# A change to a kernel

A Trainium2 kernel in raw Bass for eight cores. Each change is traced through the code before it is run; then its result is given, and at the end why.

## The inputs

From the reference program:

~~~python
kernel_name = 'mk_seq_preln_d1_jaxref_1024_ed0070'
def setup_inputs(seed: int = 0):
    np.random.seed(seed)
    _w = jnp.asarray
    def _L0_attn_setup():
        import jax, jax.numpy as jnp
        import numpy as np
        NUM_HEADS = 16
        USE_MASKING = True
        NEG_INF = -1000000000.0
        key = jax.random.key(seed)
        k1, k2 = jax.random.split(key)
        B, S, D = (2, 2048, 1024)
        x = jax.random.normal(k1, (B, S, D), dtype=jnp.float32)
        qkv_weights = jax.random.normal(k2, (D, 3 * D), dtype=jnp.float32) * (1.0 / np.sqrt(D))
        return {'x': x, 'qkv_weights': qkv_weights}
    _L0_attn_in = _L0_attn_setup()
    def _L0_ffn_setup():
        import jax, jax.numpy as jnp
        import numpy as np
        B, S, H = (2, 1024, 1024)
        DFF = 2048
        E = 8
        TOPK = 2
        def _expert_ffn(x, w1, b1, w2, b2, wg, bg, w3, b3):
            x1 = jnp.einsum('bsh,hf->bsf', x, w1) + b1
            x2 = jnp.einsum('bsh,hf->bsf', x, w2) + b2
            z = x1 * x2
            s = jax.nn.silu(jnp.einsum('bsf,fg->bsg', z, wg) + bg)
            return jnp.einsum('bsg,gh->bsh', s, w3) + b3
        key = jax.random.key(seed)
        ks = jax.random.split(key, 12)
        sc = 0.02
        return {'x': jax.random.normal(ks[0], (B, S, H), jnp.float32), 'gate_w': jax.random.normal(ks[1], (H, E), jnp.float32) * sc, 'gate_b': jnp.zeros((E,), jnp.float32), 'w1': jax.random.normal(ks[2], (E, H, DFF), jnp.float32) * sc, 'b1': jnp.zeros((E, DFF), jnp.float32), 'w2': jax.random.normal(ks[3], (E, H, DFF), jnp.float32) * sc, 'b2': jnp.zeros((E, DFF), jnp.float32), 'wg': jax.random.normal(ks[4], (E, DFF, DFF), jnp.float32) * sc, 'bg': jnp.zeros((E, DFF), jnp.float32), 'w3': jax.random.normal(ks[5], (E, DFF, H), jnp.float32) * sc, 'b3': jnp.zeros((E, H), jnp.float32)}
    _L0_ffn_in = _L0_ffn_setup()
    _d = {
        "L0_attn_x": _L0_attn_in["x"],
        "L0_attn_qkv_weights": _L0_attn_in["qkv_weights"],
        "L0_ffn_gate_w": _L0_ffn_in["gate_w"],
        "L0_ffn_gate_b": _L0_ffn_in["gate_b"],
        "L0_ffn_w1": _L0_ffn_in["w1"],
        "L0_ffn_b1": _L0_ffn_in["b1"],
        "L0_ffn_w2": _L0_ffn_in["w2"],
        "L0_ffn_b2": _L0_ffn_in["b2"],
        "L0_ffn_wg": _L0_ffn_in["wg"],
        "L0_ffn_bg": _L0_ffn_in["bg"],
        "L0_ffn_w3": _L0_ffn_in["w3"],
        "L0_ffn_b3": _L0_ffn_in["b3"],
    }
    _x0 = _d["L0_attn_x"]
    _d["L0_attn_x"] = jax.random.normal(jax.random.fold_in(jax.random.key(seed), 1), (4, 4096, 1024), dtype=_x0.dtype)
    del _x0
    return _d
~~~

## The kernel

This version passes the check below. Parts that the changes do not touch are left out, as marked.

~~~python
import numpy as np
import ml_dtypes
import collections
from contextlib import ExitStack
import concourse.bass as bass
import concourse.mybir as mybir
from concourse.bass_utils import run_bass_kernel_spmd
F32 = mybir.dt.float32
BF16 = mybir.dt.bfloat16
I32 = mybir.dt.int32
AF = mybir.ActivationFunctionType
ALU = mybir.AluOpType
AX = mybir.AxisListType
B, S, D = 4, 4096, 1024
NH, DH = 16, 64
E, DFF = 8, 2048
NT = 16
NT_SEQ = 32
HC = 8
FC = DFF // 128
GC = DFF // 128
NEG = -1.0e9
NHP = NH // 2
NPB = 6
PLAG = 3
def attention_order():
    ev = []
    def put(time, kind, hp, a, h=0, b=0):
        ev.append((time, len(ev), kind, hp, a, h, b))
# ... lines 30 to 62 left out
    order, ring, count = [], [None] * 3, collections.Counter()
    n = 0
    for _, _, kind, hp, a, h, b in ev:
        slot = before = None
# ... lines 67 to 74 left out
ORDER = attention_order()
TAKEN = {"K": "a_k", "Q": "a_q", "V": "v_v", "M": "v_m", "T": "v_t", "S": "a_p", "X": "v_x"}
TB = 256
NTT = TB // 128
CAP = 2048 // TB
NBLK = 4096 // TB + E - 1
NDYN = NBLK - E
NFIRST = 33
NCH = 20
CHUNK = 4096
CST = {}
_o = 0
for _n, _w in (("iota8", 8), ("kT", CAP), ("tri", 64), ("ib", NDYN), ("b1", E), ("icp", NCH), ("pcol", 1)):
    CST[_n] = (_o, _o + _w)
    _o += _w
NCST = _o
SEMS = (
# ... lines 92 to 97 left out
    "p_a2", "p_a", "a_x2", "v_z", "p_b", "a_s", "p_c", "v_y", "v_out",
)
def build_program():
    nc = bass.Bass("TRN2", target_bir_lowering=False)
    din = {}
    din["x_seq"] = nc.dram_tensor("x_seq", [NT_SEQ, 128, D], F32, kind="ExternalInput").ap()
    din["wq"] = nc.dram_tensor("wq", [NHP * 128, D], F32, kind="ExternalInput").ap()
    din["wk"] = nc.dram_tensor("wk", [NHP // 2 * 128, 2 * D], F32, kind="ExternalInput").ap()
    din["wv"] = nc.dram_tensor("wv", [NHP // 2 * 128, 2 * D], F32, kind="ExternalInput").ap()
    din["gate_w"] = nc.dram_tensor("gate_w", [D, E], F32, kind="ExternalInput").ap()
    din["gate_b"] = nc.dram_tensor("gate_b", [1, E], F32, kind="ExternalInput").ap()
    din["wtab"] = nc.dram_tensor("wtab", [E * NCH * 128, CHUNK], F32, kind="ExternalInput").ap()
    din["btab"] = nc.dram_tensor("btab", [E * 128, 48], F32, kind="ExternalInput").ap()
    din["b3"] = nc.dram_tensor("b3", [E, D], F32, kind="ExternalInput").ap()
    din["cst"] = nc.dram_tensor("cst", [128, NCST], F32, kind="ExternalInput").ap()
    din["cbf"] = nc.dram_tensor("cbf", [128, 7 * 128], BF16, kind="ExternalInput").ap()
    din["ident_f"] = nc.dram_tensor("ident_f", [128, 128], F32, kind="ExternalInput").ap()
    out_hbm = nc.dram_tensor("out", [NT, 128, D], F32, kind="ExternalOutput").ap()
    scr = {}
    scr["wq"] = nc.dram_tensor("scr_wq", [NHP * 128, D], BF16, kind="Internal").ap()
    scr["wk"] = nc.dram_tensor("scr_wk", [NHP // 2 * 128, 2 * D], BF16, kind="Internal").ap()
    scr["wv"] = nc.dram_tensor("scr_wv", [NHP // 2 * 128, 2 * D], BF16, kind="Internal").ap()
    scr["att"] = nc.dram_tensor("scr_att", [NT, 128, D], F32, kind="Internal").ap()
    scr["w"] = nc.dram_tensor("scr_w", [(E - 1) * NCH * 128, CHUNK], BF16, kind="Internal").ap()
    scr["b3"] = nc.dram_tensor("scr_b3", [E, D], BF16, kind="Internal").ap()
    scr["x2"] = nc.dram_tensor("scr_x2", [NT, 128, D], F32, kind="Internal").ap()
    scr["xd"] = nc.dram_tensor("scr_xd", [NBLK * TB, D], BF16, kind="Internal").ap()
    scr["y"] = nc.dram_tensor("scr_y", [NBLK * TB, D], F32, kind="Internal").ap()
    with ExitStack() as ctx:
        sb = lambda n, s_, dt: ctx.enter_context(nc.sbuf_tensor(n, s_, dt))
        sm = {n: ctx.enter_context(nc.semaphore(n)) for n in SEMS}
        xst_sem = [ctx.enter_context(nc.semaphore(f"q_xst{j}")) for j in range(8)]
        wq_sem, wk_sem, wv_sem = (ctx.enter_context(nc.semaphore(f"q_w{j}")) for j in "qkv")
        qs_sem = [ctx.enter_context(nc.semaphore(f"q_qs{j}")) for j in range(2)]
        att_sem = [ctx.enter_context(nc.semaphore(f"q_att{j}")) for j in range(4)]
        xo_sem = [ctx.enter_context(nc.semaphore(f"q_xo{j}")) for j in range(NT // 4)]
        w_sem = [ctx.enter_context(nc.semaphore(f"g_w{c}")) for c in range(NCH)]
        ws_sem = [ctx.enter_context(nc.semaphore(f"q_ws{c}")) for c in range(NCH)]
        bs_sem = [ctx.enter_context(nc.semaphore(f"q_bs{j}")) for j in range(2)]
        b_sem = [ctx.enter_context(nc.semaphore(f"g_b{j}")) for j in range(2)]
        b3_sem = [ctx.enter_context(nc.semaphore(f"g_b3{j}")) for j in range(2)]
        y_sem = [ctx.enter_context(nc.semaphore(f"q_y{j}")) for j in range(2 * NTT)]
        x2l_sem = [ctx.enter_context(nc.semaphore(f"q_x2l{j}")) for j in range(4)]
        ga_sem = [ctx.enter_context(nc.semaphore(f"g_ga{j}")) for j in range(4)]
        gb_sem = [ctx.enter_context(nc.semaphore(f"g_gb{j}")) for j in range(4)]
        st_sem = [ctx.enter_context(nc.semaphore(f"q_st{j}")) for j in range(4)]
        cbf = sb("cbf_sb", [128, 7 * 128], BF16)
        tri_sb, ident_bf, sel = (cbf[:, k * 128:(k + 1) * 128] for k in range(3))
# ... lines 146 to 151 left out
        tw = sb("tw", [128, 2 * NT], F32)
        dst1 = sb("dst1", [128, NT], I32)
        dst2 = sb("dst2", [128, NT], I32)
# ... lines 155 to 158 left out
        asb = lambda n, s_, dt: actx.enter_context(nc.sbuf_tensor(n, s_, dt))
        aps = lambda n, s_, dt: actx.enter_context(nc.psum_tensor(n, s_, dt))
# ... lines 161 to 167 left out
        zero_sb = asb("zero_sb", [128, D], BF16)
        with ExitStack() as lctx:
            lsb = lambda n, s_, dt: lctx.enter_context(nc.sbuf_tensor(n, s_, dt))
# ... lines 171 to 175 left out
            psTR = [lctx.enter_context(nc.psum_tensor(f"psTR{j}", [128, 1024], BF16)) for j in range(4)]
        kT = [asb(f"kT{j}", [128, S], BF16) for j in range(4)]
# ... lines 178 to 186 left out
        ring = [aps(f"ring{j}", [128, 1024], F32) for j in range(3)]
        acc = aps("acc", [128, 1024], F32)
        actx.close()
        with ExitStack() as l2ctx:
            l2sb = lambda n, s_, dt: l2ctx.enter_context(nc.sbuf_tensor(n, s_, dt))
            l2ps = lambda n, s_, dt: l2ctx.enter_context(nc.psum_tensor(n, s_, dt))
            junk2 = l2sb("junk2", [128, D], BF16)
            xn2 = l2sb("xn2", [128, NT * D], BF16)
            xn2T = [l2sb(f"xn2T{j}", [128, HC * 128], BF16) for j in range(2)]
            x2 = l2sb("x2", [128, NT * D], F32)
# ... lines 197 to 217 left out
        fsb = lambda n, s_, dt: ctx.enter_context(nc.sbuf_tensor(n, s_, dt))
        xrow = fsb("xrow", [128, NTT * D], BF16)
# ... lines 220 to 223 left out
        y_sb = fsb("y_sb", [128, NTT * D], F32)
        bias = [fsb(f"bias{j}", [128, 48], F32) for j in range(2)]
        b3r = [fsb(f"b3r{j}", [2, D], BF16) for j in range(2)]
        with ExitStack() as wctx:
            wbuf = [wctx.enter_context(nc.sbuf_tensor(f"wbuf{c}", [128, CHUNK], BF16)) for c in range(NCH)]
        psA1 = [ctx.enter_context(nc.psum_tensor(f"psA1{j}", [128, 512], F32)) for j in range(2)]
        psA2 = [ctx.enter_context(nc.psum_tensor(f"psA2{j}", [128, 512], F32)) for j in range(2)]
        psB = [ctx.enter_context(nc.psum_tensor(f"psB{j}", [128, 512], F32)) for j in range(2)]
        psC = [ctx.enter_context(nc.psum_tensor(f"psC{j}", [128, 512], F32)) for j in range(2)]
        xo = [fsb(f"xo{j}", [128, D], F32) for j in range(4)]
        ya = [fsb(f"ya{j}", [128, D], F32) for j in range(4)]
        yb = [fsb(f"yb{j}", [128, D], F32) for j in range(4)]
        def cc(name):
            return cst[:, CST[name][0]:CST[name][1]]
        def te(buf):
            return buf[:, :].rearrange("p (t e) -> p t e", e=E)
        def per_tile(ap):
            return ap.rearrange("p (t o) -> p t o", o=1).broadcast_to([128, NT, E])
        def per_expert(ap, n):
            return ap.rearrange("p (o e) -> p o e", o=1).broadcast_to([128, n, E])
        def sync_program(q):
            q.dma_start(out=cbf[:, :], in_=din["cbf"]).then_inc(sm["q_const"], 16)
            q.dma_start(out=cst[:, :], in_=din["cst"]).then_inc(sm["q_const"], 16)
            q.dma_start(out=ident_f[:, :], in_=din["ident_f"]).then_inc(sm["q_const"], 16)
            for n in range(NT_SEQ):
                if n >= 8:
                    q.wait_ge(sm["a_xn"], n - 7)
                q.dma_start(out=xst[n % 8][:, :], in_=din["x_seq"][n]).then_inc(xst_sem[n % 8], 16)
            def load_q(hp):
                q.dma_start(out=wq_sl[:, :], in_=scr["wq"][hp * 128:(hp + 1) * 128, :]).then_inc(wq_sem, 16)
            def load_k(p2):
                q.dma_start(out=wk_sl[:, :], in_=scr["wk"][p2 * 128:(p2 + 1) * 128, :]).then_inc(wk_sem, 16)
            def load_v(p2):
                q.dma_start(out=wv_sl[:, :], in_=scr["wv"][p2 * 128:(p2 + 1) * 128, :]).then_inc(wv_sem, 16)
            def swap_q(hp):
                q.wait_ge(sm["a_q"], 4 * (hp + 1))
                buf = qT[hp % 2]
                for k in range(2):
                    q.dma_start(out=buf[64 * k:64 * k + 64, 2048:4096],
                                in_=buf[64 - 64 * k:128 - 64 * k, 0:2048]).then_inc(qs_sem[hp % 2], 16)
            def store_att(hp):
                for g in range(4):
                    n = hp * 4 + g
                    q.wait_ge(sm["v_x"], 2 * n + 2)
                    q.dma_start(out=scr["att"][4 * g:4 * g + 4, :, hp * 128:(hp + 1) * 128].rearrange("a p d -> p a d"),
                                in_=att[n % 4][:, :].rearrange("p (a d) -> p a d", a=4)).then_inc(att_sem[n % 4], 16)
# ... lines 270 to 285 left out
            store_att(NHP - 1)
            q.wait_ge(sm["q_zero"], 16)
            for j in range(4):
                q.wait_ge(att_sem[j], 16 * NHP)
            for i in range(NT):
                q.dma_start(out=x2[:, i * D:(i + 1) * D], in_=din["x_seq"][2 * i]).then_inc(xo_sem[i // 4], 16)
                q.dma_start(out=atl[i][:, :], in_=scr["att"][i]).then_inc(xo_sem[i // 4], 16)
            for i in range(NT):
                q.wait_ge(sm["v_add"], i + 1)
                q.dma_start(out=scr["x2"][i], in_=x2[:, i * D:(i + 1) * D]).then_inc(sm["q_x2d"], 16)
            q.wait_ge(sm["g_xd"], 32 * 16)
            q.wait_ge(sm["q_x2d"], 16 * NT)
            def load_biases(e):
                q.dma_start(out=bias[e % 2][:, :], in_=din["btab"][e * 128:(e + 1) * 128, :]).then_inc(bs_sem[e % 2], 16)
                q.dma_start(out=b3r[e % 2][0:1, :], in_=scr["b3"][e:e + 1, :]).then_inc(bs_sem[e % 2], 16)
            def load_piece(e, c):
                q.wait_ge(sm["g_cast"], 16 * (5 * e + c // 4 + 2))
                r = (e * NCH + c) * 128
                q.dma_start(out=wbuf[c][:, :], in_=scr["w"][r:r + 128, :]).then_inc(ws_sem[c], 16)
            def store_y(b, m):
                hh, tt = m // NTT, m % NTT
                q.wait_ge(sm["v_y"], b * 2 * NTT + m + 1)
                r = b * TB + tt * 128
                q.dma_start(out=scr["y"][r:r + 128, hh * 512:(hh + 1) * 512],
                            in_=y_sb[:, tt * D + hh * 512:tt * D + (hh + 1) * 512]).then_inc(y_sem[m], 16)
# ... lines 311 to 313 left out
            for b in range(NBLK):
                if b + 1 < E:
                    if b:
                        q.wait_ge(sm["a_s"], GC * b)
                        q.wait_ge(sm["v_z"], FC * b)
                        q.wait_ge(sm["p_c"], 2 * NTT * b)
                    load_biases(b + 1)
                if b + 1 < E - 1:
                    for c in range(16):
                        if c < 8:
                            q.wait_ge(sm["p_a"], FC * b + 4 * (c // 2) + 4)
                        else:
                            q.wait_ge(sm["p_b"], GC * b + 2 * (c - 8) + 2)
                        load_piece(b + 1, c)
                for hh in range(2):
                    for tt in range(NTT):
                        store_y(b, hh * NTT + tt)
                    if b + 1 < E - 1:
                        for c in (16 + 2 * hh, 17 + 2 * hh):
                            q.wait_ge(sm["p_c"], 2 * NTT * b + NTT * (hh + 1))
                            load_piece(b + 1, c)
            q.wait_ge(sm["p_c"], NBLK * 2 * NTT)
            for i in range(NT + 2):
                if i < NT:
                    j = i % 4
                    if i >= 4:
                        q.wait_ge(st_sem[j], 16 * (i // 4))
                    q.dma_start(out=xo[j][:, :], in_=scr["x2"][i]).then_inc(x2l_sem[j], 16)
                if i >= 2:
                    n = i - 2
                    q.wait_ge(sm["v_out"], n + 1)
                    q.dma_start(out=out_hbm[n], in_=xo[n % 4][:, :]).then_inc(st_sem[n % 4], 16)
            for j in range(4):
                q.wait_ge(st_sem[j], 16 * (NT // 4))
        def gpsimd_program(g):
# ... lines 349 to 351 left out
            g.dma_start(out=gw_sb[:, :].rearrange("p (c e) -> p c e", c=HC),
                        in_=din["gate_w"].rearrange("(c p) e -> p c e", p=128)).then_inc(sm["g_gate"], 16)
            g.memset(ones_sb[:, :], 1.0).then_inc(sm["g_ones"], 1)
            g.memset(zero_sb[:, :], 0.0).then_inc(sm["g_ones"], 1)
            for j in range(3):
# ... lines 357 to 359 left out
            for nm in ("wq", "wk", "wv"):
                g.dma_start(out=scr[nm][128:, :], in_=din[nm][128:, :]).then_inc(sm["g_qkv"], 16)
            g.wait_ge(sm["g_qkv"], 48)
            g.dma_start(out=scr["b3"], in_=din["b3"]).then_inc(sm["g_cast"], 16)
            rows = 4 * 128
            def cast(n):
                g.wait_ge(sm["g_cast"], 16 * (n + 1))
                g.dma_start(out=scr["w"][n * rows:(n + 1) * rows, :],
                            in_=din["wtab"][n * rows:(n + 1) * rows, :]).then_inc(sm["g_cast"], 16)
            def piece_free(b, c):
                if c < 8:
                    g.wait_ge(sm["p_a"], FC * (b - 1) + 4 * (c // 2) + 4)
                elif c < 16:
                    g.wait_ge(sm["p_b"], GC * (b - 1) + 2 * (c - 8) + 2)
                else:
                    g.wait_ge(sm["p_c"], 2 * NTT * (b - 1) + NTT * ((c - 16) // 2 + 1))
            for n in range(NFIRST):
                cast(n)
            g.wait_ge(sm["g_cast"], 16 * (NFIRST + 1))
            g.wait_ge(sm["q_zero"], 16)
            g.wait_ge(sm["a_xn"], NT_SEQ + NT)
            g.wait_ge(sm["v_idx"], 1)
            for i in range(NT):
                for dst in (dst1, dst2):
                    g.indirect_dma_start(out=scr["xd"], out_offset=bass.IndirectOffsetOnAxis(ap=dst[:, i:i + 1], axis=0),
                                         in_=xn2[:, i * D:(i + 1) * D], in_offset=None).then_inc(sm["g_xd"], 16)
            last_row = g.to_reg((E - 1) * NCH * 128 - 1)
            for n in range(NFIRST, (E - 1) * NCH // 4):
                cast(n)
# ... lines 389 to 392 left out
            g.wait_ge(sm["g_cast"], 16 * ((E - 1) * NCH // 4 + 1))
            for b in range(E, NBLK):
                j, d = b % 2, b - E
                g.wait_ge(sm["a_s"], GC * (b - 1))
                g.wait_ge(sm["v_z"], FC * (b - 1))
                g.wait_ge(sm["p_c"], 2 * NTT * (b - 1))
                g.indirect_dma_start(out=bias[j][:, :], out_offset=None, in_=din["btab"],
                                     in_offset=bass.IndirectOffsetOnAxis(ap=idxb[:, d:d + 1], axis=0)
# ... lines 401 to 411 left out
            g.wait_ge(sm["p_c"], NBLK * 2 * NTT)
            for m in range(2 * NTT):
                g.wait_ge(y_sem[m], 16 * NBLK)
            for i in range(NT):
                j = i % 4
                if i >= 4:
                    g.wait_ge(sm["v_out"], i - 3)
                g.indirect_dma_start(out=ya[j][:, :], out_offset=None, in_=scr["y"],
                                     in_offset=bass.IndirectOffsetOnAxis(ap=dst1[:, i:i + 1], axis=0)
                                     ).then_inc(ga_sem[j], 16)
                g.indirect_dma_start(out=yb[j][:, :], out_offset=None, in_=scr["y"],
                                     in_offset=bass.IndirectOffsetOnAxis(ap=dst2[:, i:i + 1], axis=0)
                                     ).then_inc(gb_sem[j], 16)
        def tensor_program(t):
            t.wait_ge(sm["q_const"], 48)
            for n in range(NT_SEQ):
                t.wait_ge(sm["a_xn"], n + 1)
# ... lines 429 to 534 left out
            t.wait_ge(sm["g_gate"], 32)
            t.wait_ge(sm["g_ones"], 1)
            for i in range(NT):
                sl, n = i % 2, NT_SEQ + i
# ... lines 539 to 541 left out
                for hc in range(HC):
                    ins = t.transpose(psT2[sl][:, hc * 128:(hc + 1) * 128],
                                      xn2[:, i * D + hc * 128: i * D + (hc + 1) * 128], ident_bf)
# ... lines 545 to 562 left out
            def rows_back(b, tt):
                if tt == 0:
                    t.wait_ge(sm["q_xr"], 16 * (b + 1))
                if b >= 2:
                    t.wait_ge(sm["v_y"], (b - 1) * 2 * NTT)
                for hc in range(HC):
                    ins = t.transpose(psC[tt % 2][:, :].bitcast(BF16)[:, hc * 128:(hc + 1) * 128],
                                      xrow[:, tt * D + hc * 128: tt * D + (hc + 1) * 128], ident_bf)
                ins.then_inc(sm["p_xt"], 1)
            t.wait_ge(sm["v_idx"], 1)
            for tt in range(NTT):
                rows_back(0, tt)
            for b in range(NBLK):
                x = xT[b % 2]
                t.wait_ge(sm["v_xT2"], NTT * (b + 1))
                for f in range(FC):
# ... lines 579 to 582 left out
                    if m >= 2:
                        t.wait_ge(sm["v_z"], m - 1)
                    for ps, wb in ((psA2, wbuf[f // 4 * 2 + 1]), (psA1, wbuf[f // 4 * 2])):
                        for hc in range(HC):
# ... lines 587 to 612 left out
                for m in range(2 * NTT):
# ... lines 614 to 619 left out
                    for gc in range(GC):
# ... lines 621 to 623 left out
                        if m == 0:
                            t.wait_ge(sm["a_s"], b * GC + gc + 1)
                        ins = t.matmul(psC[m % 2][:, :], s_sb[:, gc * TB + tt * 128:gc * TB + (tt + 1) * 128],
                                       wbuf[16 + hh * 2 + gc // 8][:, (gc % 8) * 512:(gc % 8 + 1) * 512],
                                       start=False, stop=(gc == GC - 1))
                    ins.then_inc(sm["p_c"], 1)
        def vector_program(v):
            own = [0]
            def step(ins):
                ins.then_inc(sm["v_self"], 1)
                own[0] += 1
            def settle():
                v.wait_ge(sm["v_self"], own[0])
            def stats(n4):
                for k in range(4):
                    n = n4 * 4 + k
                    v.wait_ge(xst_sem[n % 8], 16 * (n // 8 + 1))
                    for c in range(2):
                        step(v.bn_stats(bns[:, k * 12 + c * 6:k * 12 + c * 6 + 6],
                                        xst[n % 8][:, c * 512:(c + 1) * 512]))
                settle()
                for k in range(4):
                    step(v.bn_aggr(mv[n4 % 2][:, 2 * k:2 * k + 2], bns[:, k * 12:k * 12 + 12]))
                settle()
                v.tensor_scalar(sd1[n4 % 2][:, 0:4], mv[n4 % 2][:, :].rearrange("p (k o) -> p k o", o=2)[:, :, 1],
                                1.0e-5, None, ALU.add).then_inc(sm["v_var"], 1)
            def scales(n4):
                v.wait_ge(sm["a_sd"], n4 + 1)
                step(v.reciprocal(sd1[n4 % 2][:, 4:8], sd1[n4 % 2][:, 0:4]))
                settle()
                v.scalar_tensor_tensor(sd1[n4 % 2][:, 8:12],
                                       mv[n4 % 2][:, :].rearrange("p (k o) -> p k o", o=2)[:, :, 0], -1.0,
                                       sd1[n4 % 2][:, 4:8], ALU.mult, ALU.mult).then_inc(sm["v_nb"], 1)
            stats(0)
            for n4 in range(NT_SEQ // 4):
# ... lines 659 to 725 left out
            def residual(i4):
                v.wait_ge(xo_sem[i4], 8 * 16)
                for i in range(4 * i4, 4 * i4 + 4):
                    v.scalar_tensor_tensor(x2[:, i * D:(i + 1) * D], x2[:, i * D:(i + 1) * D], 1.0, atl[i][:, :],
                                           ALU.mult, ALU.add, accum_out=sm1[:, i:i + 1]).then_inc(sm["v_add"], 1)
            def col(k, i4):
                return st2[:, k * NT + 4 * i4:k * NT + 4 * i4 + 4]
# ... lines 733 to 764 left out
                step(v.scalar_tensor_tensor(te(cnd), te(oh), -8.0, per_expert(cc("iota8"), NT),
                                            ALU.mult, ALU.add))
# ... lines 767 to 782 left out
            step(v.tensor_tensor(te(pos), rank, per_expert(cc("b1"), NT), ALU.add))
# ... lines 784 to 804 left out
            step(v.tensor_tensor(base, base, cc("b1"), ALU.subtract))
# ... lines 806 to 815 left out
            step(v.tensor_scalar(idxb[:, :], eb[:, 0:NDYN], 128.0, cc("pcol"), ALU.mult, ALU.add))
# ... lines 817 to 834 left out
            v.tensor_copy(dst2[:, :], m2).then_inc(sm["v_idx"], 1)
            def rows_kept(b, tt):
                v.wait_ge(sm["p_xt"], b * NTT + tt + 1)
                v.tensor_copy(xT[b % 2][:, :].rearrange("p (c q2) -> p c q2", c=HC)[:, :, tt * 128:(tt + 1) * 128],
                              psC[tt % 2][:, :].bitcast(BF16).rearrange("p (c q2) -> p c q2", c=HC)
                              ).then_inc(sm["v_xT2"], 1)
            for tt in range(NTT):
                rows_kept(0, tt)
            for b in range(NBLK):
# ... lines 844 to 847 left out
                for f in range(FC):
                    m = b * FC + f
                    v.wait_ge(sm["p_a"], m + 1)
                    v.wait_ge(sm["a_x2"], m + 1)
                    v.scalar_tensor_tensor(z_sb[:, f * TB:(f + 1) * TB], psA1[f % 2][:, 0:TB],
                                           bias[b % 2][:, f:f + 1], x2t[f % 2][:, :],
                                           ALU.add, ALU.mult).then_inc(sm["v_z"], 1)
                if b + 1 < NBLK:
                    for tt in range(NTT):
                        rows_kept(b + 1, tt)
                for m in range(2 * NTT):
                    hh, tt = m // NTT, m % NTT
                    v.wait_ge(sm["p_c"], b * 2 * NTT + m + 1)
                    if b:
                        v.wait_ge(y_sem[m], 16 * b)
                    v.tensor_copy(y_sb[:, tt * D + hh * 512:tt * D + (hh + 1) * 512],
                                  psC[m % 2][:, :]).then_inc(sm["v_y"], 1)
            v.wait_ge(sm["a_sig"], 1)
            for i in range(NT):
                j = i % 4
                v.wait_ge(x2l_sem[j], 16 * (i // 4 + 1))
                v.wait_ge(ga_sem[j], 16 * (i // 4 + 1))
                step(v.scalar_tensor_tensor(xo[j][:, :], ya[j][:, :], tw[:, i:i + 1], xo[j][:, :],
                                            ALU.mult, ALU.add))
                settle()
                v.wait_ge(gb_sem[j], 16 * (i // 4 + 1))
                v.scalar_tensor_tensor(xo[j][:, :], yb[j][:, :], tw[:, NT + i:NT + i + 1], xo[j][:, :],
                                       ALU.mult, ALU.add).then_inc(sm["v_out"], 1)
        def scalar_program(a):
            def roots(n4, buf):
                a.wait_ge(sm["v_var"], n4 + 1)
                a.activation(buf, buf, AF.Sqrt).then_inc(sm["a_sd"], 1)
# ... lines 880 to 891 left out
            a.wait_ge(sm["g_ones"], 2)
            a.dma_start(out=scr["xd"].rearrange("(n p) d -> p n d", p=128),
                        in_=zero_sb[:, :].rearrange("p (o d) -> p o d", o=1).broadcast_to(
                            [128, NBLK * NTT, D])).then_inc(sm["q_zero"], 16)
# ... lines 896 to 928 left out
            def squares(i4):
                for i in range(4 * i4, 4 * i4 + 4):
                    a.wait_ge(sm["v_add"], i + 1)
                    if i:
                        a.wait_ge(sm["a_sq"], i)
                    a.activation(junk2[:, :], x2[:, i * D:(i + 1) * D], AF.Square,
                                 accum_out=sq1[:, i:i + 1]).then_inc(sm["a_sq"], 1)
            squares(0)
            for i4 in range(NT // 4):
                roots(NT_SEQ // 4 + i4, st2[:, 2 * NT + 4 * i4:2 * NT + 4 * i4 + 4])
                a.wait_ge(sm["v_nb"], NT_SEQ // 4 + i4 + 1)
                for i in range(4 * i4, 4 * i4 + 4):
                    a.activation(xn2[:, i * D:(i + 1) * D], x2[:, i * D:(i + 1) * D], AF.Identity,
# ... lines 942 to 945 left out
            a.wait_ge(sm["v_top"], 1)
            a.activation(tw[:, :], tw[:, :], AF.Sigmoid).then_inc(sm["a_sig"], 1)
            def load_rows(b):
                a.dma_start(out=xrow[:, :].rearrange("p (t d) -> p t d", t=NTT),
                            in_=scr["xd"][b * TB:(b + 1) * TB, :].rearrange("(t p) d -> p t d", p=128)
                            ).then_inc(sm["q_xr"], 16)
            a.wait_ge(sm["v_idx"], 1)
            a.wait_ge(sm["g_xd"], 32 * 16)
            a.wait_ge(sm["q_x2d"], 16 * NT)
            load_rows(0)
            for b in range(NBLK):
# ... lines 957 to 961 left out
                for f in range(FC):
                    m = b * FC + f
                    a.wait_ge(sm["p_a2"], m + 1)
                    if m >= 2:
                        a.wait_ge(sm["v_z"], m - 1)
                    a.activation(x2t[f % 2][:, :], psA2[f % 2][:, 0:TB], AF.Identity,
                                 bias=bs[:, 16 + f:17 + f]).then_inc(sm["a_x2"], 1)
                    if f == 1 and b + 1 < NBLK:
                        a.wait_ge(sm["p_xt"], NTT * (b + 1))
                        load_rows(b + 1)
                for gc in range(GC):
                    m = b * GC + gc
                    a.wait_ge(sm["p_b"], m + 1)
                    if gc == 0 and b:
                        a.wait_ge(sm["p_c"], 2 * NTT * b)
                    a.activation(s_sb[:, gc * TB:(gc + 1) * TB], psB[gc % 2][:, 0:TB], AF.Silu,
                                 bias=bs[:, 32 + gc:33 + gc]).then_inc(sm["a_s"], 1)
        with nc.Block() as block:
            block.sync(sync_program)
# ... lines 981 to 985 left out
_CACHE = {}
def _get_program():
    if "nc" not in _CACHE:
        _CACHE["nc"] = build_program()
    return _CACHE["nc"]
def kernel(**inputs):
# ... lines 992 to 1000 left out
    tok_of = [np.concatenate([b_of[p], 64 + b_of[p]]) for p in range(2)]
# ... lines 1002 to 1012 left out
    for nm, val in (("iota8", np.arange(E)), ("kT", TB * (1 + np.arange(CAP))), ("tri", np.triu(np.ones((E, E))).reshape(-1)),
                    ("ib", np.arange(NDYN)), ("b1", TB * np.arange(E)), ("icp", None), ("pcol", np.arange(128)[:, None])):
# ... lines 1015 to 1051 left out
    res = run_bass_kernel_spmd(nc, in_maps, core_ids=list(range(8)))
    out = np.empty((B, S, D), dtype=np.float32)
    ov = out.reshape(B, NT, 2, 128, D)
    for c in range(8):
        ov[c >> 1, :, c & 1][:, tok_of[c & 1]] = res.results[c]["out"]
    return out
~~~

## The check

Each version is built for the chip and then run in the instruction-level simulator with its race detector on. The run must end, and the outputs must be finite and agree with the reference within bounds. A version can fail by a data race, a semaphore race, a deadlock, NaN or inf, wrong values, a read of memory that it has not written, or a refusal by the build. The simulator fills memory that was never written with NaN and refuses most reads of bytes that still belong to an earlier tile. The race detector takes semaphore waits and drains, with what follows from them, as order. Queue order serves between TensorE's matmuls and transposes, except in the row-tile case below; on another engine it does not order a compute instruction's write after an earlier compute instruction's read, whatever the distance. It also counts as data races, when nothing orders them, two engines on one PSUM bank and 32-partition quadrant, reads included; two matmuls from different row tiles of one tiling mode into one bank and quadrant; and two Pool instructions in which different Q7 cores both read or both write the same 16 partitions, the cores being counted from each operand's start partition. A wait on an engine's compute instruction covers its earlier compute instructions. Most reads of SBUF or PSUM bytes last written under another tensor's name are refused, padding included.

## Change 1, to the kernel above

~~~diff
--- before.py
+++ after.py
@@ -84,10 +84,11 @@
 CHUNK = 4096
 CST = {}
 _o = 0
-for _n, _w in (("iota8", 8), ("kT", CAP), ("tri", 64), ("ib", NDYN), ("b1", E), ("icp", NCH), ("pcol", 1)):
+for _n, _w in (("iota8", 8), ("kT", CAP), ("tri", 64), ("ib", NDYN), ("b1", E), ("icp", NCH), ("pcol", 1), ("slot", NBLK * NTT)):
     CST[_n] = (_o, _o + _w)
     _o += _w
 NCST = _o
+DX = D + 8
 SEMS = (
     "g_wk0", "g_wq0", "g_wv0", "g_qkv", "g_gate", "g_ones", "g_vones", "q_const", "v_self",
     "v_var", "a_sd", "v_nb", "a_xn", "p_tr", "v_xT", "v_add", "a_sq",
@@ -95,7 +96,7 @@
     "p_s", "a_p", "p_pv", "a_oc", "p_x", "v_x",
     "q_x2d", "q_zero", "v_lg", "v_top", "a_sig", "v_oh", "p_rank", "v_idx",
     "g_xd", "q_xr", "p_xt", "v_xT2", "p_g", "g_cast",
-    "p_a2", "p_a", "a_x2", "v_z", "p_b", "a_s", "p_c", "v_y", "v_out",
+    "p_a2", "p_a", "a_x2", "v_z", "p_b", "a_s", "p_c", "v_y", "v_tok", "v_ext",
 )
 def build_program():
     nc = bass.Bass("TRN2", target_bir_lowering=False)
@@ -112,7 +113,7 @@
     din["cst"] = nc.dram_tensor("cst", [128, NCST], F32, kind="ExternalInput").ap()
     din["cbf"] = nc.dram_tensor("cbf", [128, 7 * 128], BF16, kind="ExternalInput").ap()
     din["ident_f"] = nc.dram_tensor("ident_f", [128, 128], F32, kind="ExternalInput").ap()
-    out_hbm = nc.dram_tensor("out", [NT, 128, D], F32, kind="ExternalOutput").ap()
+    out_hbm = nc.dram_tensor("out", [(NT + 1) * 128, D], F32, kind="ExternalOutput").ap()
     scr = {}
     scr["wq"] = nc.dram_tensor("scr_wq", [NHP * 128, D], BF16, kind="Internal").ap()
     scr["wk"] = nc.dram_tensor("scr_wk", [NHP // 2 * 128, 2 * D], BF16, kind="Internal").ap()
@@ -120,9 +121,7 @@
     scr["att"] = nc.dram_tensor("scr_att", [NT, 128, D], F32, kind="Internal").ap()
     scr["w"] = nc.dram_tensor("scr_w", [(E - 1) * NCH * 128, CHUNK], BF16, kind="Internal").ap()
     scr["b3"] = nc.dram_tensor("scr_b3", [E, D], BF16, kind="Internal").ap()
-    scr["x2"] = nc.dram_tensor("scr_x2", [NT, 128, D], F32, kind="Internal").ap()
-    scr["xd"] = nc.dram_tensor("scr_xd", [NBLK * TB, D], BF16, kind="Internal").ap()
-    scr["y"] = nc.dram_tensor("scr_y", [NBLK * TB, D], F32, kind="Internal").ap()
+    scr["xd"] = nc.dram_tensor("scr_xd", [NBLK * TB, DX // 2], F32, kind="Internal").ap()
     with ExitStack() as ctx:
         sb = lambda n, s_, dt: ctx.enter_context(nc.sbuf_tensor(n, s_, dt))
         sm = {n: ctx.enter_context(nc.semaphore(n)) for n in SEMS}
@@ -136,11 +135,7 @@
         bs_sem = [ctx.enter_context(nc.semaphore(f"q_bs{j}")) for j in range(2)]
         b_sem = [ctx.enter_context(nc.semaphore(f"g_b{j}")) for j in range(2)]
         b3_sem = [ctx.enter_context(nc.semaphore(f"g_b3{j}")) for j in range(2)]
-        y_sem = [ctx.enter_context(nc.semaphore(f"q_y{j}")) for j in range(2 * NTT)]
-        x2l_sem = [ctx.enter_context(nc.semaphore(f"q_x2l{j}")) for j in range(4)]
-        ga_sem = [ctx.enter_context(nc.semaphore(f"g_ga{j}")) for j in range(4)]
-        gb_sem = [ctx.enter_context(nc.semaphore(f"g_gb{j}")) for j in range(4)]
-        st_sem = [ctx.enter_context(nc.semaphore(f"q_st{j}")) for j in range(4)]
+        y_sem = [ctx.enter_context(nc.semaphore(f"g_y{j}")) for j in range(NTT)]
         cbf = sb("cbf_sb", [128, 7 * 128], BF16)
         tri_sb, ident_bf, sel = (cbf[:, k * 128:(k + 1) * 128] for k in range(3))
         mask_max = [cbf[:, 384 + k * 128:512 + k * 128] for k in range(2)]
@@ -165,7 +160,7 @@
         wk_sl = asb("wk_sl", [128, 2 * D], BF16)
         wv_sl = asb("wv_sl", [128, 2 * D], BF16)
         ident_f = asb("identf_sb", [128, 128], F32)
-        zero_sb = asb("zero_sb", [128, D], BF16)
+        zero_sb = asb("zero_sb", [128, DX // 2], F32)
         with ExitStack() as lctx:
             lsb = lambda n, s_, dt: lctx.enter_context(nc.sbuf_tensor(n, s_, dt))
             xst = [lsb(f"xst{j}", [128, D], F32) for j in range(8)]
@@ -191,7 +186,8 @@
             l2sb = lambda n, s_, dt: l2ctx.enter_context(nc.sbuf_tensor(n, s_, dt))
             l2ps = lambda n, s_, dt: l2ctx.enter_context(nc.psum_tensor(n, s_, dt))
             junk2 = l2sb("junk2", [128, D], BF16)
-            xn2 = l2sb("xn2", [128, NT * D], BF16)
+            xn2 = l2sb("xn2", [128, NT * DX // 2], F32)
+            xn2b = xn2[:, :].bitcast(BF16)
             xn2T = [l2sb(f"xn2T{j}", [128, HC * 128], BF16) for j in range(2)]
             x2 = l2sb("x2", [128, NT * D], F32)
             atl = [l2sb(f"atl{j}", [128, D], F32) for j in range(NT)]
@@ -216,11 +212,15 @@
             psR = l2ps("psR", [128, 512], F32)
             psN = l2ps("psN", [128, 512], F32)
         fsb = lambda n, s_, dt: ctx.enter_context(nc.sbuf_tensor(n, s_, dt))
-        xrow = fsb("xrow", [128, NTT * D], BF16)
+        xrow = fsb("xrow", [128, NTT * DX // 2], F32)
+        xrowb = xrow[:, :].bitcast(BF16)
         xT = [fsb(f"xT{j}", [128, HC * TB], BF16) for j in range(2)]
         z_sb = fsb("z_sb", [128, FC * TB], BF16)
         s_sb = fsb("s_sb", [128, GC * TB], BF16)
         x2t = [fsb(f"x2t{j}", [128, TB], BF16) for j in range(2)]
+        pick = [fsb(f"pick{j}", [128, NTT], F32) for j in range(4)]
+        wrow = [fsb(f"wrow{j}", [128, NTT], F32) for j in range(2)]
+        trow = [fsb(f"trow{j}", [128, NTT], I32) for j in range(2)]
         y_sb = fsb("y_sb", [128, NTT * D], F32)
         bias = [fsb(f"bias{j}", [128, 48], F32) for j in range(2)]
         b3r = [fsb(f"b3r{j}", [2, D], BF16) for j in range(2)]
@@ -230,9 +230,6 @@
         psA2 = [ctx.enter_context(nc.psum_tensor(f"psA2{j}", [128, 512], F32)) for j in range(2)]
         psB = [ctx.enter_context(nc.psum_tensor(f"psB{j}", [128, 512], F32)) for j in range(2)]
         psC = [ctx.enter_context(nc.psum_tensor(f"psC{j}", [128, 512], F32)) for j in range(2)]
-        xo = [fsb(f"xo{j}", [128, D], F32) for j in range(4)]
-        ya = [fsb(f"ya{j}", [128, D], F32) for j in range(4)]
-        yb = [fsb(f"yb{j}", [128, D], F32) for j in range(4)]
         def cc(name):
             return cst[:, CST[name][0]:CST[name][1]]
         def te(buf):
@@ -292,9 +289,10 @@
                 q.dma_start(out=atl[i][:, :], in_=scr["att"][i]).then_inc(xo_sem[i // 4], 16)
             for i in range(NT):
                 q.wait_ge(sm["v_add"], i + 1)
-                q.dma_start(out=scr["x2"][i], in_=x2[:, i * D:(i + 1) * D]).then_inc(sm["q_x2d"], 16)
+                q.dma_start(out=out_hbm[i * 128:(i + 1) * 128, :], in_=x2[:, i * D:(i + 1) * D]).then_inc(sm["q_x2d"], 16)
+            q.dma_start(out=out_hbm[NT * 128:, :], in_=x2[:, 0:D]).then_inc(sm["q_x2d"], 16)
             q.wait_ge(sm["g_xd"], 32 * 16)
-            q.wait_ge(sm["q_x2d"], 16 * NT)
+            q.wait_ge(sm["q_x2d"], 16 * (NT + 1))
             def load_biases(e):
                 q.dma_start(out=bias[e % 2][:, :], in_=din["btab"][e * 128:(e + 1) * 128, :]).then_inc(bs_sem[e % 2], 16)
                 q.dma_start(out=b3r[e % 2][0:1, :], in_=scr["b3"][e:e + 1, :]).then_inc(bs_sem[e % 2], 16)
@@ -302,16 +300,10 @@
                 q.wait_ge(sm["g_cast"], 16 * (5 * e + c // 4 + 2))
                 r = (e * NCH + c) * 128
                 q.dma_start(out=wbuf[c][:, :], in_=scr["w"][r:r + 128, :]).then_inc(ws_sem[c], 16)
-            def store_y(b, m):
-                hh, tt = m // NTT, m % NTT
-                q.wait_ge(sm["v_y"], b * 2 * NTT + m + 1)
-                r = b * TB + tt * 128
-                q.dma_start(out=scr["y"][r:r + 128, hh * 512:(hh + 1) * 512],
-                            in_=y_sb[:, tt * D + hh * 512:tt * D + (hh + 1) * 512]).then_inc(y_sem[m], 16)
             load_biases(0)
             for c in range(NCH):
                 load_piece(0, c)
-            for b in range(NBLK):
+            for b in range(E - 1):
                 if b + 1 < E:
                     if b:
                         q.wait_ge(sm["a_s"], GC * b)
@@ -325,26 +317,11 @@
                         else:
                             q.wait_ge(sm["p_b"], GC * b + 2 * (c - 8) + 2)
                         load_piece(b + 1, c)
-                for hh in range(2):
-                    for tt in range(NTT):
-                        store_y(b, hh * NTT + tt)
-                    if b + 1 < E - 1:
+                if b + 1 < E - 1:
+                    for hh in range(2):
                         for c in (16 + 2 * hh, 17 + 2 * hh):
                             q.wait_ge(sm["p_c"], 2 * NTT * b + NTT * (hh + 1))
                             load_piece(b + 1, c)
-            q.wait_ge(sm["p_c"], NBLK * 2 * NTT)
-            for i in range(NT + 2):
-                if i < NT:
-                    j = i % 4
-                    if i >= 4:
-                        q.wait_ge(st_sem[j], 16 * (i // 4))
-                    q.dma_start(out=xo[j][:, :], in_=scr["x2"][i]).then_inc(x2l_sem[j], 16)
-                if i >= 2:
-                    n = i - 2
-                    q.wait_ge(sm["v_out"], n + 1)
-                    q.dma_start(out=out_hbm[n], in_=xo[n % 4][:, :]).then_inc(st_sem[n % 4], 16)
-            for j in range(4):
-                q.wait_ge(st_sem[j], 16 * (NT // 4))
         def gpsimd_program(g):
             for buf, nm, sem in ((wk_sl, "wk", sm["g_wk0"]), (wq_sl, "wq", sm["g_wq0"]), (wv_sl, "wv", sm["g_wv0"])):
                 g.dma_start(out=buf[:, :], in_=din[nm][0:128, :]).then_inc(sem, 16)
@@ -352,7 +329,8 @@
             g.dma_start(out=gw_sb[:, :].rearrange("p (c e) -> p c e", c=HC),
                         in_=din["gate_w"].rearrange("(c p) e -> p c e", p=128)).then_inc(sm["g_gate"], 16)
             g.memset(ones_sb[:, :], 1.0).then_inc(sm["g_ones"], 1)
-            g.memset(zero_sb[:, :], 0.0).then_inc(sm["g_ones"], 1)
+            g.memset(zero_sb[:, 0:D // 2], 0.0).then_inc(sm["g_ones"], 1)
+            g.memset(zero_sb[:, D // 2 + 1:DX // 2], 0.0).then_inc(sm["g_ones"], 1)
             for j in range(3):
                 g.memset(vS[j][:, :].rearrange("p (t f) -> p t f", f=192)[:, :, 64:128], 1.0).then_inc(sm["g_vones"], 1)
             g.wait_ge(sm["g_gate"], 32)
@@ -382,14 +360,27 @@
             for i in range(NT):
                 for dst in (dst1, dst2):
                     g.indirect_dma_start(out=scr["xd"], out_offset=bass.IndirectOffsetOnAxis(ap=dst[:, i:i + 1], axis=0),
-                                         in_=xn2[:, i * D:(i + 1) * D], in_offset=None).then_inc(sm["g_xd"], 16)
+                                         in_=xn2[:, i * DX // 2:(i + 1) * DX // 2], in_offset=None).then_inc(sm["g_xd"], 16)
             last_row = g.to_reg((E - 1) * NCH * 128 - 1)
-            for n in range(NFIRST, (E - 1) * NCH // 4):
-                cast(n)
+            def add_rows(b):
+                for j in range(NTT):
+                    if b:
+                        g.wait_ge(y_sem[j], 16 * b)
+                for tt in range(NTT):
+                    g.wait_ge(sm["v_y"], b * 2 * NTT + NTT + tt + 1)
+                    g.indirect_dma_start(out=out_hbm,
+                                         out_offset=bass.IndirectOffsetOnAxis(ap=trow[b % 2][:, tt:tt + 1], axis=0),
+                                         in_=y_sb[:, tt * D:(tt + 1) * D], in_offset=None,
+                                         compute_op=ALU.add).then_inc(y_sem[tt], 16)
+            for b in range(E - 2):
+                add_rows(b)
+                if NFIRST + b < (E - 1) * NCH // 4:
+                    cast(NFIRST + b)
             for c in range(NCH):
                 piece_free(E - 1, c)
                 r = ((E - 1) * NCH + c) * 128
                 g.dma_start(out=wbuf[c][:, :], in_=din["wtab"][r:r + 128, :]).then_inc(w_sem[c], 16)
+            add_rows(E - 2)
             g.wait_ge(sm["g_cast"], 16 * ((E - 1) * NCH // 4 + 1))
             for b in range(E, NBLK):
                 j, d = b % 2, b - E
@@ -409,19 +400,10 @@
                                              ap=idxw[:, d * NCH + c:d * NCH + c + 1], axis=0),
                                          bounds_check=last_row, oob_is_err=False
                                          ).then_inc(w_sem[c], 16)
-            g.wait_ge(sm["p_c"], NBLK * 2 * NTT)
-            for m in range(2 * NTT):
-                g.wait_ge(y_sem[m], 16 * NBLK)
-            for i in range(NT):
-                j = i % 4
-                if i >= 4:
-                    g.wait_ge(sm["v_out"], i - 3)
-                g.indirect_dma_start(out=ya[j][:, :], out_offset=None, in_=scr["y"],
-                                     in_offset=bass.IndirectOffsetOnAxis(ap=dst1[:, i:i + 1], axis=0)
-                                     ).then_inc(ga_sem[j], 16)
-                g.indirect_dma_start(out=yb[j][:, :], out_offset=None, in_=scr["y"],
-                                     in_offset=bass.IndirectOffsetOnAxis(ap=dst2[:, i:i + 1], axis=0)
-                                     ).then_inc(gb_sem[j], 16)
+                add_rows(b - 1)
+            add_rows(NBLK - 1)
+            for j in range(NTT):
+                g.wait_ge(y_sem[j], 16 * NBLK)
         def tensor_program(t):
             t.wait_ge(sm["q_const"], 48)
             for n in range(NT_SEQ):
@@ -541,7 +523,7 @@
                     t.wait_ge(sm["v_xT"], n - 1)
                 for hc in range(HC):
                     ins = t.transpose(psT2[sl][:, hc * 128:(hc + 1) * 128],
-                                      xn2[:, i * D + hc * 128: i * D + (hc + 1) * 128], ident_bf)
+                                      xn2b[:, i * DX + hc * 128: i * DX + (hc + 1) * 128], ident_bf)
                 ins.then_inc(sm["p_tr"], 1)
                 t.wait_ge(sm["v_xT"], n + 1)
                 if i >= 2:
@@ -567,7 +549,7 @@
                     t.wait_ge(sm["v_y"], (b - 1) * 2 * NTT)
                 for hc in range(HC):
                     ins = t.transpose(psC[tt % 2][:, :].bitcast(BF16)[:, hc * 128:(hc + 1) * 128],
-                                      xrow[:, tt * D + hc * 128: tt * D + (hc + 1) * 128], ident_bf)
+                                      xrowb[:, tt * DX + hc * 128: tt * DX + (hc + 1) * 128], ident_bf)
                 ins.then_inc(sm["p_xt"], 1)
             t.wait_ge(sm["v_idx"], 1)
             for tt in range(NTT):
@@ -634,6 +616,9 @@
                 own[0] += 1
             def settle():
                 v.wait_ge(sm["v_self"], own[0])
+            v.wait_ge(sm["q_const"], 48)
+            v.tensor_scalar(zero_sb[:, D // 2:D // 2 + 1], cc("pcol"), float(NT * 128), None,
+                            ALU.add).then_inc(sm["v_tok"], 1)
             def stats(n4):
                 for k in range(4):
                     n = n4 * 4 + k
@@ -832,12 +817,36 @@
             settle()
             step(v.tensor_copy(dst1[:, :], m1))
             settle()
-            v.tensor_copy(dst2[:, :], m2).then_inc(sm["v_idx"], 1)
+            step(v.tensor_copy(dst2[:, :], m2))
+            ext = xn2[:, :].rearrange("p (t f) -> p t f", f=DX // 2)
+            step(v.tensor_copy(ext[:, :, D // 2], cc("icp")[:, 0:NT]))
+            step(v.tensor_copy(ext[:, :, D // 2 + 1], m1))
+            v.wait_ge(sm["a_sig"], 1)
+            step(v.tensor_copy(ext[:, :, D // 2 + 2], tw[:, 0:NT]))
+            settle()
+            v.tensor_copy(ext[:, :, D // 2 + 3], tw[:, NT:2 * NT]).then_inc(sm["v_idx"], 1)
             def rows_kept(b, tt):
                 v.wait_ge(sm["p_xt"], b * NTT + tt + 1)
                 v.tensor_copy(xT[b % 2][:, :].rearrange("p (c q2) -> p c q2", c=HC)[:, :, tt * 128:(tt + 1) * 128],
                               psC[tt % 2][:, :].bitcast(BF16).rearrange("p (c q2) -> p c q2", c=HC)
                               ).then_inc(sm["v_xT2"], 1)
+            def weights_kept(b):
+                xf = xrow[:, :].rearrange("p (t f) -> p t f", f=DX // 2)
+                slot = cc("slot")[:, b * NTT:(b + 1) * NTT]
+                v.wait_ge(sm["q_xr"], 16 * (b + 1))
+                if b >= 2:
+                    for j in range(NTT):
+                        v.wait_ge(y_sem[j], 16 * (b - 1))
+                step(v.tensor_copy(trow[b % 2][:, :], xf[:, :, D // 2]))
+                step(v.tensor_tensor(pick[0][:, :], xf[:, :, D // 2 + 1], slot, ALU.is_equal))
+                step(v.tensor_tensor(pick[1][:, :], xf[:, :, D // 2 + 1], slot, ALU.not_equal))
+                settle()
+                step(v.tensor_tensor(pick[2][:, :], xf[:, :, D // 2 + 2], pick[0][:, :], ALU.mult))
+                v.tensor_tensor(pick[3][:, :], xf[:, :, D // 2 + 3], pick[1][:, :], ALU.mult).then_inc(sm["v_ext"], 1)
+                settle()
+                v.wait_ge(sm["v_ext"], b + 1)
+                step(v.tensor_tensor(wrow[b % 2][:, :], pick[2][:, :], pick[3][:, :], ALU.add))
+            weights_kept(0)
             for tt in range(NTT):
                 rows_kept(0, tt)
             for b in range(NBLK):
@@ -853,26 +862,17 @@
                                            bias[b % 2][:, f:f + 1], x2t[f % 2][:, :],
                                            ALU.add, ALU.mult).then_inc(sm["v_z"], 1)
                 if b + 1 < NBLK:
+                    weights_kept(b + 1)
                     for tt in range(NTT):
                         rows_kept(b + 1, tt)
+                settle()
                 for m in range(2 * NTT):
                     hh, tt = m // NTT, m % NTT
                     v.wait_ge(sm["p_c"], b * 2 * NTT + m + 1)
                     if b:
-                        v.wait_ge(y_sem[m], 16 * b)
-                    v.tensor_copy(y_sb[:, tt * D + hh * 512:tt * D + (hh + 1) * 512],
-                                  psC[m % 2][:, :]).then_inc(sm["v_y"], 1)
-            v.wait_ge(sm["a_sig"], 1)
-            for i in range(NT):
-                j = i % 4
-                v.wait_ge(x2l_sem[j], 16 * (i // 4 + 1))
-                v.wait_ge(ga_sem[j], 16 * (i // 4 + 1))
-                step(v.scalar_tensor_tensor(xo[j][:, :], ya[j][:, :], tw[:, i:i + 1], xo[j][:, :],
-                                            ALU.mult, ALU.add))
-                settle()
-                v.wait_ge(gb_sem[j], 16 * (i // 4 + 1))
-                v.scalar_tensor_tensor(xo[j][:, :], yb[j][:, :], tw[:, NT + i:NT + i + 1], xo[j][:, :],
-                                       ALU.mult, ALU.add).then_inc(sm["v_out"], 1)
+                        v.wait_ge(y_sem[tt], 16 * b)
+                    v.tensor_scalar(y_sb[:, tt * D + hh * 512:tt * D + (hh + 1) * 512], psC[m % 2][:, :],
+                                    wrow[b % 2][:, tt:tt + 1], None, ALU.mult).then_inc(sm["v_y"], 1)
         def scalar_program(a):
             def roots(n4, buf):
                 a.wait_ge(sm["v_var"], n4 + 1)
@@ -889,10 +889,11 @@
                 if n4 + 1 < NT_SEQ // 4:
                     roots(n4 + 1, sd1[(n4 + 1) % 2][:, 0:4])
             a.wait_ge(sm["v_xT"], NT_SEQ)
-            a.wait_ge(sm["g_ones"], 2)
+            a.wait_ge(sm["g_ones"], 3)
+            a.wait_ge(sm["v_tok"], 1)
             a.dma_start(out=scr["xd"].rearrange("(n p) d -> p n d", p=128),
                         in_=zero_sb[:, :].rearrange("p (o d) -> p o d", o=1).broadcast_to(
-                            [128, NBLK * NTT, D])).then_inc(sm["q_zero"], 16)
+                            [128, NBLK * NTT, DX // 2])).then_inc(sm["q_zero"], 16)
             done = collections.Counter()
             for kind, hp, g, h, b, slot, before in ORDER:
                 done[kind] += 1
@@ -938,7 +939,7 @@
                 roots(NT_SEQ // 4 + i4, st2[:, 2 * NT + 4 * i4:2 * NT + 4 * i4 + 4])
                 a.wait_ge(sm["v_nb"], NT_SEQ // 4 + i4 + 1)
                 for i in range(4 * i4, 4 * i4 + 4):
-                    a.activation(xn2[:, i * D:(i + 1) * D], x2[:, i * D:(i + 1) * D], AF.Identity,
+                    a.activation(xn2b[:, i * DX:i * DX + D], x2[:, i * D:(i + 1) * D], AF.Identity,
                                  bias=st2[:, 4 * NT + i:4 * NT + i + 1],
                                  scale=st2[:, 3 * NT + i:3 * NT + i + 1]).then_inc(sm["a_xn"], 1)
                 if i4 + 1 < NT // 4:
@@ -951,7 +952,7 @@
                             ).then_inc(sm["q_xr"], 16)
             a.wait_ge(sm["v_idx"], 1)
             a.wait_ge(sm["g_xd"], 32 * 16)
-            a.wait_ge(sm["q_x2d"], 16 * NT)
+            a.wait_ge(sm["q_x2d"], 16 * (NT + 1))
             load_rows(0)
             for b in range(NBLK):
                 bs = bias[b % 2]
@@ -968,6 +969,7 @@
                                  bias=bs[:, 16 + f:17 + f]).then_inc(sm["a_x2"], 1)
                     if f == 1 and b + 1 < NBLK:
                         a.wait_ge(sm["p_xt"], NTT * (b + 1))
+                        a.wait_ge(sm["v_ext"], b + 1)
                         load_rows(b + 1)
                 for gc in range(GC):
                     m = b * GC + gc
@@ -1011,7 +1013,8 @@
         btab[:, :, n * 16:(n + 1) * 16] = arr(nm).reshape(E, 16, 128).transpose(0, 2, 1)
     cst = np.empty((128, NCST), np.float32)
     for nm, val in (("iota8", np.arange(E)), ("kT", TB * (1 + np.arange(CAP))), ("tri", np.triu(np.ones((E, E))).reshape(-1)),
-                    ("ib", np.arange(NDYN)), ("b1", TB * np.arange(E)), ("icp", None), ("pcol", np.arange(128)[:, None])):
+                    ("ib", np.arange(NDYN)), ("b1", TB * np.arange(E)), ("icp", None), ("pcol", np.arange(128)[:, None]),
+                    ("slot", 128 * np.arange(NBLK * NTT)[None, :] + np.arange(128)[:, None])):
         if nm == "icp":
             val = 128 * np.arange(NCH)[None, :] + np.arange(128)[:, None]
         cst[:, CST[nm][0]:CST[nm][1]] = val
@@ -1053,5 +1056,5 @@
     out = np.empty((B, S, D), dtype=np.float32)
     ov = out.reshape(B, NT, 2, 128, D)
     for c in range(8):
-        ov[c >> 1, :, c & 1][:, tok_of[c & 1]] = res.results[c]["out"]
+        ov[c >> 1, :, c & 1][:, tok_of[c & 1]] = res.results[c]["out"][:NT * 128].reshape(NT, 128, D)
     return out
~~~

### Trace

1. The diff in order.
- Constants: `cst` gains `slot` (46 columns), and `DX = 1032`.
- Semaphores: `v_out` goes; `v_tok` and `v_ext` come.
- DRAM: `out` becomes 2176 rows; `scr["x2"]` and `scr["y"]` go; `scr["xd"]` becomes 5888 x 516 fp32.
- `y_sem` becomes two semaphores, incremented by Pool DMAs; four families go.
- SBUF: `zero_sb`, `xn2` and `xrow` are fp32 with four extra words per row; `pick`, `wrow` and `trow` are new; `xo`, `ya` and `yb` go.
- sync: x2 goes to `out`, plus a 17th store to rows 2048 on; `store_y` and the final combine go.
- gpsimd: split memset, wider scatter, `add_rows` accumulating into `out`, two casts moved, final gathers gone.
- tensor: indices through the bf16 views.
- vector: token fill, `ext` columns, `weights_kept`, scaled evacuation.
- scalar: wider fill, waits on `v_tok` and `v_ext`. Host: the slice `[:NT * 128]`.

2. Who writes each word of `zero_sb`? Pool writes columns 0 to 511 and 513 to 515. Vector writes column 512 with `pcol + 2048`, after `q_const` reaches 48. ACT waits `g_ones` at 3 and `v_tok` at 1 before the fill. All 516 words are written, on disjoint bytes. A padding row p therefore holds token 2048 + p, slot 0 and two zero weights.

3. Who writes each word of an `xn2` row? The activation fills bf16 elements i*1032 to i*1032+1023, which are fp32 words 516i to 516i+511. The `ext` copies fill words 512 to 515: token `icp` = 128i + p, `m1`, and the two halves of `tw`. The read of `tw` follows the wait on `a_sig`. The last copy increments `v_idx` after a `settle()`, and Pool waits `v_idx` before scattering. The scatter slice is 516i to 516(i+1), fully written.
Can the new early wait on `a_sig` deadlock? ACT needs only `v_top` before the sigmoid, and reaches its own `v_idx` wait afterwards. The exact `v_top` increment line is left out, but the name's use before the index arithmetic gives no cycle in the printed lines.

4. Does the weight selection match? Row b*256 + tt*128 + p equals `slot` column 2b + tt at partition p. `is_equal` with `m1` selects the first weight and `not_equal` the second; padding gives 0. The values are integers below 5888, exact in fp32.

5. Vector hazards in `weights_kept`. `pick[0]` and `pick[1]` are settled before use. `pick[2]` is a step covered by `settle`, and `pick[3]` by the `v_ext` wait. The read of `pick[2]` and `pick[3]` into `wrow` is a step, so the next block's first settle precedes the overwrite.
`wrow[b % 2]` at b = 2: its earlier reader is block 0's evacuation. The wait `y_sem[j] >= 16` means the adds of block 0 ended, and those waited `v_y` 3 and 4, which cover all four evacuations. At b = 22 the wait is 16*21, so block 20 is done. `trow` is freed by the same waits.
`xrow` reload: `load_rows(b + 1)` waits `p_xt` 2(b+1) and `v_ext` b+1, covering PE and vector readers.

6. `y_sb` reuse and operand legality. The evacuation of block b waits `y_sem[tt] >= 16*b`, so block b-1's add has read that tile. `tensor_scalar` takes one PSUM tensor and a pointer scalar in SBUF, writing fp32 to SBUF; legal. Accumulation during DMA belongs on the Pool queue, where it is.

7. Deadlock by hand.
- b = 0: `add_rows(0)` waits `v_y` 3 and 4, with no `y_sem` wait; cast 33 follows. Cast 34 follows `add_rows(1)`. `load_piece(6, 12..19)` needs them when sync is in block 5, so they arrive early enough.
- b = 6: `piece_free(7, 19)` waits `p_c` 28. The evacuations of block 6 need `y_sem` 96, given by `add_rows(5)`, issued earlier. Then `add_rows(6)` runs.
- b = 8: pieces wait block 7's progress; block 7's evacuations need `y_sem` 112, from `add_rows(6)`. `add_rows(7)` ends the iteration.
- b = 22: `add_rows(21)`, then `add_rows(22)` and a final wait of 16*23. No cycle appears.

8. Is `out` initialised before the first add? ACT waits `q_x2d` at 16*17 before `load_rows(0)`, and `v_y` follows from that through PE. Sync's removed waits guarded only removed DMAs, and sync still waits `q_x2d` 272 before overwriting x2's bytes.

9. Space. `xo`, `ya` and `yb` vanish; the visible growth during the expert phase is `slot` 184 bytes, `xrow` 32 and the small tiles. Declarations are partly left out, so the total cannot be formed.

10. Do the accumulates overlap? Across blocks, `add_rows(b)` first waits both `y_sem` at 16*b. Within a block, the loop
`for tt in range(NTT): g.wait_ge(sm["v_y"], b * 2 * NTT + NTT + tt + 1)`
issues tt = 0 after `v_y` 4b+3 and tt = 1 after 4b+4. Nothing makes tt = 1 wait on `y_sem[0]`. Real tokens are distinct, since both tiles belong to one expert and a token's two experts differ.
Padding is another matter: the fill gives every row group the same token column, 2048 + p. Row p of tile 0 and row p of tile 1 share an `out` row when both are padding.

11. Does that occur? There are 5888 slots for 4096 assignments, so 1792 are padding. For no overlap, each block could hold at most 128 padding rows, each only opposite a real row. An expert's last block with fewer than 128 rows, or any unused block, breaks this: in an unused block all 128 rows of both tiles name rows 2048 to 2175. Needing all 23 blocks with every remainder at least 128 is impossible for these counts.

12. Can anything else order the pair? The Trainium skill's DMA page says that two DMAs on one engine or queue are unordered without the completion semaphore, and that an accumulate beside another access to the same bytes must wait for the earlier semaphore. The only chain from DMA tt = 0 to DMA tt = 1 is the Pool queue's issue order. The vector's `v_y` 4b+4 does not depend on block b's first add. So the pair is unordered. Values survive: padding adds 0 times a finite y, and the host drops those rows.
The `xd` scatters are also mutually unordered, but their slots are distinct, so they say nothing against tracking real rows.

13. Weighing. Values, initialisation and waits for real rows hold. The one fault is the pair of read-modify-write DMAs on the dump rows of `out` inside one block, present whenever both tiles have padding at one p. The forecast is a data race in DRAM; the doubt is whether the detector follows the rows of an indirect accumulate.

Verdict before the run: it fails with a data race (chance of passing: 36 in 100).

### Result

The version failed with a data race.

~~~text
RaceCondition: Single-core race (core 0)
READ(out) without proper synchronization with prior op WRITE(out) that updates g_y0 to 160, but this READ only waited on g_y0 >= 144. Both are SDMA packets (numbered per (queue, engine) ring, over the whole run, in the order their producers registered them): prior is packet #180 on SWDGE queue 0 (qPoolDynamic) engine 0; current is packet #181 on SWDGE queue 0 (qPoolDynamic) engine 0: same ring (engine 0), but no packet from #180 up to (not including) #181 carries DMB, and a bit on the later packet itself orders nothing before it. Remedy: DMB on the earlier packet (or one between them) if the p [cut]
Prior Instruction I-1143 :  PL DMACopy out=[dt.float32@out_set:[[1024, 2176], [1, 1024]]] in=[dt.float32@y_sb_set:[[2048, 128], [1, 1024]], dt.int32@trow1_set:[[2, 128], [1, 1]], R[Pool_last_index]] queue=qPoolDynamic mode=Copy oob_is_err=True cce_op=AluOpType.add single_packet=False ant_dge_precooked=False  update:S[g_y0]+=16
Current Instruction I-1146 :  PL DMACopy out=[dt.float32@out_set:[[1024, 2176], [1, 1024]]] in=[dt.float32@y_sb_set+1024:[[2048, 128], [1, 1024]], dt.int32@trow1_set+1:[[2, 128], [1, 1]], R[Pool_last_index]] queue=qPoolDynamic mode=Copy oob_is_err=True cce_op=AluOpType.add single_packet=False ant_dge_precooked=False  update:S[g_y1]+=16
~~~

## Trying a fix

Steps 10 to 12 found this. I-1143 is block 9's add for `tt` 0, raising g_y0 to 160; I-1146, its add for `tt` 1, reads `out` after waiting only for 144. The repair supplies the completion wait on `y_sem[0]` between the two adds.

~~~diff
--- before.py
+++ after.py
@@ -368,4 +368,6 @@
                         g.wait_ge(y_sem[j], 16 * b)
                 for tt in range(NTT):
+                    if tt:
+                        g.wait_ge(y_sem[tt - 1], 16 * (b + 1))
                     g.wait_ge(sm["v_y"], b * 2 * NTT + NTT + tt + 1)
                     g.indirect_dma_start(out=out_hbm,
~~~

In block 9 the second add now waits for g_y0 at 160, so its read follows the first add's landed write; the waits at the head of `add_rows` already order the blocks. The first add needs only `v_y`, which does not depend on the new wait, so no cycle is expected. No buffer or semaphore is added. What remains is a fault in blocks after 9, or in the values, that the race hid. Chance of passing: 87 in 100.

The patched version passed the check.

The run confirms that the added wait is enough for the check; it does not show which rows collided, and the patched version was not run on a chip. The patch cures the fault and gives up the overlap of a block's two adds. "The first add needs only `v_y`" is false after block 0, where it waits for both `y_sem` at `16 * b` too. Separate dump rows for each tile would keep the two adds off each other's rows; no run shows whether the check would then pass.

## Why change 1 failed

The rule, from the Trainium skill's DMA page: an accumulate reads its destination and writes it later, so an earlier DMA on the same bytes must have completed. Before the change, plain stores wrote disjoint parts of `scr["y"]`.

The hazard is real on a chip: a write can be lost. On dump rows it costs nothing, since padding adds zero times a finite y and `[:NT * 128]` drops those rows.

The trace in hindsight. The forecast before the first run was right in its verdict. Step 10 decided it, with "Nothing makes tt = 1 wait on `y_sem[0]`". Step 11 supplied the shared rows and step 12 the missing order.

The counts in steps 5, 7 and 8 recompute: `v_y` 3 and 4, `p_c` 28, `y_sem` 96 and 112, `q_x2d` 272.

Step 13's doubt, whether the detector follows the rows of an indirect accumulate, is settled in part: such an accumulate is checked. That single rows are followed is suggested by the report arriving at block 9.

Step 3 rested on left-out lines for where `v_top` is incremented, and step 9 on unseen declarations. The patched version keeps both places and runs to the end.

To carry over. When a change makes scatter DMAs accumulate into DRAM, list every row that two of them can share, dump rows for padding included, and check that each add that can share a row waits for the previous add's completion count, since Pool issue order does not supply it.
